# A change to a kernel

A Trainium2 kernel in Tile for eight cores. Each change is traced through the code before it is run; then its result is given, and at the end why.

## The inputs

From the reference program:

~~~python
kernel_name = 'mk_adaln_d1_jaxref_r8_56bee1'
~~~

The reference program's inputs, by name, type and shape, before any split over the cores:

~~~text
L0_attn_x: bfloat16 [1, 2048, 256]
L0_attn_q_w: bfloat16 [256, 256]
L0_attn_k_w: bfloat16 [256, 256]
L0_attn_v_w: bfloat16 [256, 256]
L0_attn_g_w: bfloat16 [256, 256]
L0_attn_out_w: bfloat16 [256, 256]
L0_attn_fc1_w: bfloat16 [256, 1024]
L0_attn_fc1_b: bfloat16 [1024]
L0_attn_fc2_w: bfloat16 [1024, 256]
L0_attn_fc2_b: bfloat16 [256]
L0_attn_retn_norm_w: bfloat16 [256]
L0_attn_final_norm_w: bfloat16 [256]
L0_ffn_gate_w: bfloat16 [16, 256]
L0_ffn_expert_gate_up: bfloat16 [16, 352, 256]
L0_ffn_expert_down: bfloat16 [16, 256, 176]
L0_ffn_shared_gate_up: bfloat16 [1408, 256]
L0_ffn_shared_down: bfloat16 [256, 704]
L0_ffn_shared_gate_vec: bfloat16 [1, 256]
L0_c: bfloat16 [1, 256]
L0_wmod: bfloat16 [256, 1536]
~~~

## The kernel

This version passes the check below.

~~~python
import contextlib
import numpy as np
import ml_dtypes
import concourse.bass as bass
import concourse.tile as tile
from concourse import mybir
AF = mybir.ActivationFunctionType
ALU = mybir.AluOpType
AX = mybir.AxisListType
BF = mybir.dt.bfloat16
F32 = mybir.dt.float32
ALL8 = ("core_a", "core_b", "hbm")
GROUPS = [list(range(8))]
H, DH, T, EPS = 16, 16, 256, 1e-5
def input_shard_spec():
    return {
        "L0_attn_x": (None, ALL8, None),
        "L0_ffn_expert_gate_up": (ALL8, None, None),
        "L0_ffn_expert_down": (ALL8, None, None),
        "L0_ffn_shared_down": (None, ALL8),
    }
def _constants():
    bf = ml_dtypes.bfloat16
    gam = 1.0 - 2.0 ** (-5.0 - np.arange(H, dtype=np.float64))
    angle = 1.0 / 10000.0 ** np.linspace(0.0, 1.0, DH // 2)
    angle = np.concatenate([angle, angle])
    pos = np.arange(2048, dtype=np.float64)
    cos = np.cos(pos[:, None] * angle)
    sin = np.sin(pos[:, None] * angle)
    sgn = np.where(np.arange(DH) < DH // 2, -1.0, 1.0)
    loc = pos % T
    vdec = 0.25 * gam[None, :] ** (-loc[:, None])
    s = (1.0 - gam[None, :] ** (pos[:, None] + 1)) / (1.0 - gam[None, :])
    invf2 = s * gam[None, :] ** (-2.0 * loc[:, None]) / 16.0
    def shard(t):
        return np.ascontiguousarray(t.reshape(8, 2, 128, 32).transpose(0, 2, 1, 3).reshape(8, 128, 64))
    tab = shard(np.concatenate([vdec, invf2], axis=1)).astype(np.float32)
    cs = shard(np.concatenate([cos, sin * sgn], axis=1)).astype(bf).view(np.float32)
    ws = np.zeros((8, 128, 256))
    for r in range(8):
        for rp in range(r):
            for h in range(H):
                for d in range(DH):
                    ws[r, rp * 16 + d, (h // 8) * 128 + (h % 8) * 16 + d] = gam[h] ** (T * (r - rp))
    mine = np.concatenate([tab, cs, np.ascontiguousarray(ws.astype(bf)).view(np.float32)], axis=2)
    ident = np.eye(128)
    causal = (np.arange(128)[None, :] >= np.arange(128)[:, None]).astype(np.float64)
    bd = np.zeros((128, 136))
    for h in range(8):
        bd[h * 16:(h + 1) * 16, h * 17:(h + 1) * 17] = 1.0
    common = np.ascontiguousarray(np.concatenate([ident, causal, bd], axis=1).astype(bf)).view(np.float32)
    qm = np.zeros((128, 2), np.float32)
    par = (np.arange(128) // 16) % 2
    qm[:, 0] = par == 0
    qm[:, 1] = par == 1
    common = np.concatenate([common, qm], axis=1)
    return (np.ascontiguousarray(mine), np.ascontiguousarray(common))
def kernel(tc, ins, outs):
    with tc.manual_schedule():
        _body(tc, ins, outs)
def _body(tc, ins, outs):
    nc = tc.nc
    out = outs[0]
    mine_np, common_np = _constants()
    mine_d = nc.inline_tensor(mine_np, name="c_mine")
    common_d = nc.inline_tensor(common_np, name="c_common")
    def I(n):
        return ins[n]
    def row(n):
        return I(n).rearrange("(a n) -> a n", a=1)
    with tc.sbuf_pool(name="w", bufs=1) as P, tc.sbuf_pool(name="t2", bufs=2) as P2, \
            tc.sbuf_pool(name="t8", bufs=16) as P8, tc.tile_pool(name="dr", bufs=1, space=bass.MemoryType.DRAM) as PD, \
            tc.psum_pool(name="ptp", bufs=2) as PT, tc.psum_pool(name="pmm", bufs=4) as PM, \
            tc.psum_pool(name="pacc", bufs=2) as PA, contextlib.ExitStack() as stack:
        def psT(shape, name, dt=BF):
            return PT.tile(shape, dt, name=name, tag="tp")
        def psM(shape, name):
            return PM.tile(shape, F32, name=name, tag="mm")
        def psA(shape, name):
            return PA.tile(shape, F32, name=name, tag="acc")
        def load(eng, dst, src):
            return eng.dma_start(out=dst, in_=src)
        TT, TS, STT = nc.vector.tensor_tensor, nc.vector.tensor_scalar, nc.vector.scalar_tensor_tensor
        ACT = nc.scalar.activation
        MM = nc.tensor.matmul
        PLT = nc.gpsimd.tensor_tensor
        I32 = mybir.dt.int32
        R2 = range(2)
        def after(b, a):
            tc.add_manual_dep(b.ins, a.ins.name, mybir.DependencyInfo(mybir.DependencyClass.NoSync, mybir.DependencyReason.DATA),
                              reason="order")
        wz = P.tile([128, 512], BF, name="wz")
        nc.vector.memset(wz[:], 0.0)
        ones = P.tile([128, 128], BF, name="ones")
        nc.vector.memset(ones[:], 1.0)
        rows = P.tile([1, 768], BF, name="rows")
        x = P.tile([128, 2, 256], BF, name="x")
        for i in R2:
            load(nc.sync if i == 0 else nc.scalar, x[:, i, :], I("L0_attn_x")[0, i * 128:(i + 1) * 128, :])
        pid = nc.sync.partition_id()
        load(nc.gpsimd, rows[0:1, 0:256], I("L0_c")[:, :])
        load(nc.gpsimd, rows[0:1, 256:512], row("L0_attn_retn_norm_w"))
        load(nc.gpsimd, rows[0:1, 512:768], row("L0_attn_final_norm_w"))
        wmod = P.tile([128, 2, 1536], BF, name="wmod")
        wm = I("L0_wmod").rearrange("(k p) n -> p k n", p=128)
        common = P.tile([128, 198], F32, name="common")
        load(nc.scalar, common[:, 0:64], common_d[:, 0:64])
        load(nc.sync, wmod[:, :, 0:512], wm[:, :, 0:512])
        nc.scalar.preload_act_table(AF.Silu)
        cb16 = common[:, 0:196].bitcast(BF)
        ident, causal, bdm = cb16[:, 0:128], cb16[:, 128:256], cb16[:, 256:392]
        qm = common[:, 196:198]
        w4 = P.tile([128, 2, 1024], BF, name="w4")
        for n, nm in enumerate(["q", "k", "v", "g"]):
            if n == 2:
                cm = P.tile([128, 224], F32, name="cm")
                load(nc.sync, cm[:], mine_d[bass.ds(pid, 1)].rearrange("a p c -> (a p) c"))
                load(nc.sync, common[:, 64:198], common_d[:, 64:198])
            load(nc.sync, w4[:, :, n * 256:(n + 1) * 256], I("L0_attn_%s_w" % nm).rearrange("(k p) n -> p k n", p=128))
        tab = cm[:, 0:64].rearrange("p (i c) -> p i c", i=2)
        cs = cm[:, 64:96].bitcast(BF).rearrange("p (i c) -> p i c", i=2)
        ws = cm[:, 96:224].bitcast(BF)
        egu = I("L0_ffn_expert_gate_up").rearrange("e (g f) h -> (e g) f h", g=2)
        guA = P.tile([128, 4, 256], BF, name="guA")
        load(nc.sync, guA[:], egu[:, 0:128, :].rearrange("q f h -> f q h"))
        guB = P.tile([96, 2, 256], BF, name="guB")
        for e in R2:
            load(nc.sync, guB[48 * e:48 * e + 48], egu[2 * e:2 * e + 2, 128:176, :].rearrange("g f h -> f g h"))
        shg = P.tile([88, 2, 256], BF, name="shg")
        load(nc.sync, shg[:], I("L0_ffn_shared_gate_up").rearrange("(g f) h -> f g h", g=2)[bass.ds(pid * 88, 88)])
        load(nc.sync, wmod[:, :, 512:1536], wm[:, :, 512:1536])
        wout = P.tile([128, 2, 256], BF, name="wout")
        load(nc.sync, wout[:], I("L0_attn_out_w").rearrange("(k p) n -> p k n", p=128))
        fc1 = P.tile([128, 2, 1024], BF, name="fc1")
        fc2 = P.tile([128, 8, 256], BF, name="fc2")
        dn = P.tile([128, 4, 176], BF, name="dn")
        shd = P.tile([128, 2, 88], BF, name="shd")
        b1r = P.tile([128, 1024], BF, name="b1r")
        nc.gpsimd.memset(b1r[:], 0.0)
        b2r = P.tile([1, 256], BF, name="b2r")
        gw = P.tile([17, 256], BF, name="gw")
        def late_loads():
            load(nc.gpsimd, b1r[0:1], row("L0_attn_fc1_b"))
            load(nc.sync, shd[:], I("L0_ffn_shared_down").rearrange("(b p) i -> p b i", p=128))
            load(nc.sync, b2r[:], row("L0_attn_fc2_b"))
            load(nc.sync, gw[0:16], I("L0_ffn_gate_w")[:, :])
            load(nc.sync, dn[:], I("L0_ffn_expert_down").rearrange("e (b p) i -> p (e b) i", p=128))
            load(nc.sync, gw[16:17], I("L0_ffn_shared_gate_vec")[:, :])
        mhalf = P.tile([128, 2], F32, name="mhalf")
        nc.vector.memset(mhalf[:], -0.5)
        onef = P.tile([128, 1], F32, name="onef")
        nc.vector.memset(onef[:], 1.0)
        tiny = P.tile([128, 1], F32, name="tiny")
        nc.vector.memset(tiny[:], 1e-30)
        x1s = P.tile([128, 256], F32, name="x1s")
        root = 16.0 * np.sqrt(EPS)
        hi = float(np.float32(ml_dtypes.bfloat16(root)))
        epss = [P.tile([1, 1], BF, name="eps%d" % j) for j in R2]
        nc.vector.memset(epss[0][:], hi)
        nc.vector.memset(epss[1][:], float(root - hi))
        r8 = P.tile([128, 2, 8], F32, name="r8")
        nc.vector.memset(r8[:], -3.0e38)
        mine2 = P.tile([96, 2, 256], BF, name="mine2")
        nc.vector.memset(mine2[64:96, 1, :], 0.0)
        mine = P.tile([128, 4, 448], BF, name="mine")
        nc.vector.memset(mine[:, :, 440:448], 0.0)
        dummy = psM([128, 512], "dummy")
        for j in range(7):
            MM(dummy[:], lhsT=wz[:, 0:128], rhs=wz[:], start=True, stop=True)
        sall = P.tile([128, 272], BF, name="sall")
        wall = P.tile([128, 8, 4, 448], BF, name="wall")
        dall = P.tile([128, 8, 512], BF, name="dall")
        rall = P.tile([128, 6, 512], BF, name="rall")
        every = [P.tile([128, 8, 256], BF, name="every")]
        ev1 = P.tile([128, 8, 256], BF, name="ev")
        cc = stack.enter_context(tc.collective(
            replica_groups=GROUPS, shared_outs=[sall[:], wall[:], dall[:], rall[:], every[0][:], ev1[:]], sems=8))
        def transpose2(p, src):
            for k in R2:
                nc.tensor.transpose(p[:, k, :], src[:, k * 128:(k + 1) * 128], ident)
        PC = nc.vector.tensor_copy
        mv = P.tile([128, 2, 2], F32, name="mv1")
        sts = [P2.tile([128, 6], F32, name="l1st") for i in R2]
        ves = [P2.tile([128, 1], F32, name="ve1") for i in R2]
        rs1 = P.tile([128, 2], F32, name="rs1")
        for i in R2:
            nc.vector.bn_stats(sts[i][:], x[:, i, :])
            nc.vector.bn_aggr(mv[:, i, :], sts[i][:])
            TS(ves[i][:], mv[:, i, 1:2], EPS, None, op0=ALU.add)
            PLT(rs1[:, i:i + 1], ves[i][:], mhalf[:, 0:1], op=ALU.pow)
        late_loads()
        pcb = psM([128, 2], "pcb")
        for k in R2:
            MM(pcb[:, k:k + 1], lhsT=rows[:, k * 128:(k + 1) * 128], rhs=ones[0:1, 0:1], start=(k == 0), stop=(k == 1), skip_group_check=True)
        scc = P.tile([128, 2], BF, name="scc")
        ACT(scc[:], pcb[:], AF.Silu)
        scb = P.tile([128, 2, 128], BF, name="scb")
        nc.scalar.copy(scb[:], scc[:].unsqueeze(2).to_broadcast([128, 2, 128]))
        mc = P.tile([128, 8], F32, name="mc")
        def column(c, ps=psM):
            pn = ps([128, 2], "wcol")
            for n in R2:
                MM(pn[:, n:n + 1], lhsT=rows[:, 256 * c + n * 128:256 * c + n * 128 + 128], rhs=ones[0:1, 0:1], start=(n == 0),
                   stop=(n == 1), skip_group_check=True)
            PC(mc[:, 2 + 2 * c:4 + 2 * c], pn[:])
        column(1)
        dummy = psM([128, 512], "dummy")
        MM(dummy[:, 0:256], lhsT=wz[:, 0:128], rhs=wz[:, 0:256], start=True, stop=True)
        xh = P.tile([128, 2, 256], BF, name="xh")
        def norm1(i):
            TS(xh[:, i, :], x[:, i, :], mv[:, i, 0:1], rs1[:, i:i + 1], op0=ALU.subtract, op1=ALU.mult)
        norm1(0)
        pc = psM([128, 4], "modc")
        for n in range(4):
            for k in R2:
                MM(pc[:, n:n + 1], lhsT=wmod[:, k, n * 128:(n + 1) * 128], rhs=scc[:, k:k + 1],
                   start=(n == 0 and k == 0), stop=(n == 3 and k == 1), skip_group_check=True)
        xts = []
        ab = P.tile([128, 4], F32, name="ab")
        am = P.tile([128, 4], F32, name="am")
        for i in R2:
            p = psT([128, 2, 128], "xhT")
            if i == 1:
                STT(ab[:, 0:2], pc[:, 2:4], 1.0, mc[:, 4:6], op0=ALU.add, op1=ALU.mult)
                TT(ab[:, 2:4], pc[:, 0:2], mc[:, 4:6], op=ALU.mult)
                ACT(am[:, 0:2], pc[:, 2:4], AF.Identity, bias=onef[:])
                nc.scalar.copy(am[:, 2:4], pc[:, 0:2])
                norm1(1)
            transpose2(p, xh[:, i, :])
            xts.append(p)
            if i == 0:
                MM(dummy[:], lhsT=wz[:, 0:128], rhs=wz[:], start=True, stop=True)
        hT = P.tile([128, 2, 2, 128], BF, name="hT")
        qkb = P.tile([128, 2, 32, 2, 8], BF, name="qkb")
        qk = P.tile([128, 2, 512], BF, name="qk")
        vv = P.tile([128, 2, 16, 17], BF, name="vv")
        sg = P.tile([128, 2, 256], BF, name="sg")
        rst = P.tile([128, 2], F32, name="rst")
        rsq = P.tile([128, 2], F32, name="rsq")
        ss1 = P.tile([128, 2], F32, name="ss1")
        invf = P.tile([128, 2, 16], F32, name="invf")
        pqk, pvg = [], []
        hmT = P.tile([128, 2, 2, 128], BF, name="hmT")
        for i in R2:
            for k in R2:
                TS(hT[:, i, k, :], xts[i][:, k, :], ab[:, k:k + 1], ab[:, 2 + k:3 + k], op0=ALU.mult, op1=ALU.add)
        for k in R2:
            ACT(hmT[:, 0, k, :], xts[0][:, k, :], AF.Identity, bias=am[:, 2 + k:3 + k], scale=am[:, k:k + 1])
        for k in R2:
            TS(hmT[:, 1, k, :], xts[1][:, k, :], am[:, k:k + 1], am[:, 2 + k:3 + k], op0=ALU.mult, op1=ALU.add)
        sqs = []
        for i in R2:
            sq = P2.tile([128, 2, 128], BF, name="sqT")
            TT(sq[:], hmT[:, i], hmT[:, i], op=ALU.mult)
            sqs.append(sq)
        for i in R2:
            pq = psA([128, 512], "pqk")
            for k in R2:
                MM(pq[:], lhsT=hT[:, i, k, :], rhs=w4[:, k, 0:512], start=(k == 0), stop=(k == 1))
            pqk.append(pq)
        def wide(k, g, pt=None):
            pt = psT([128, 448], "wT") if pt is None else pt
            for e in R2:
                nc.tensor.transpose(pt[:, e * 128:(e + 1) * 128], guA[:, 2 * e + g, k * 128:(k + 1) * 128], ident)
            nc.tensor.transpose(pt[:, 256:352], guB[:, g, k * 128:(k + 1) * 128], ident[0:96, 0:96])
            nc.tensor.transpose(pt[:, 352:440], shg[:, g, k * 128:(k + 1) * 128], ident[0:88, 0:88])
            return pt
        def wide_out(k, g, pt, cp=nc.scalar.copy):
            cp(mine[:, k * 2 + g, 0:440], pt[:, 0:440])
        def project_vg(i):
            pv = psM([128, 512], "pvg")
            for k in R2:
                MM(pv[:], lhsT=hT[:, i, k, :], rhs=w4[:, k, 512:1024], start=(k == 0), stop=(k == 1))
            pvg.append(pv)
        project_vg(0)
        pss = psT([128, 2], "pss", F32)
        for i in R2:
            for k in R2:
                MM(pss[:, i:i + 1], lhsT=sqs[i][:, k, :], rhs=ones[:, 0:1], start=(i == 0 and k == 0), stop=(i == 1 and k == 1),
                   skip_group_check=True)
        project_vg(1)
        w00 = wide(0, 0)
        def evac_qk(i):
            nc.scalar.copy(qkb[:, i], pqk[i][:].rearrange("p (h j a) -> p h a j", h=32, a=2))
        def rms1():
            TS(ss1[:], pss[:], 1.0 / 256.0, EPS, op0=ALU.mult, op1=ALU.add)
        def rotary(i):
            q4 = qkb[:, i]
            m1 = P2.tile([128, 32, 16], BF, name="m1")
            m2 = P2.tile([128, 32, 2, 8], BF, name="m2")
            (TT if i == 0 else PLT)(m1[:], q4.rearrange("p h a j -> p h (a j)"), cs[:, i, 0:16].unsqueeze(1).to_broadcast([128, 32, 16]), op=ALU.mult)
            yield
            for par in R2:
                TT(m2[:, :, par, :], q4[:, :, 1 - par, :],
                   cs[:, i, 16 + par * 8:24 + par * 8].unsqueeze(1).to_broadcast([128, 32, 8]), op=ALU.mult)
            yield
            TT(qk[:, i, :], m1[:].rearrange("p h d -> p (h d)"), m2[:].rearrange("p h a j -> p (h a j)"), op=ALU.add)
            yield
            TT(vv[:, i, :, 0:16], pvg[i][:, 0:256].rearrange("p (h d) -> p h d", d=16),
               vdr[:, i].unsqueeze(2).to_broadcast([128, 16, 16]), op=ALU.mult)
            yield
        def silu_g(i):
            ACT(sg[:, i, :], pvg[i][:, 256:512], AF.Silu, scale=rst[:, i:i + 1])
        evac_qk(0)
        evac_qk(1)
        wide_out(0, 0, w00)
        rot = [rotary(0), rotary(1)]
        next(rot[0])
        next(rot[1])
        next(rot[0])
        rms1()
        PLT(rst[:], ss1[:], mhalf[:], op=ALU.pow)
        PLT(vv[:, :, :, 16], tab[:, :, 0:16], rst[:].unsqueeze(2).to_broadcast([128, 2, 16]), op=ALU.mult)
        PLT(invf[:], tab[:, :, 16:32], ss1[:].unsqueeze(2).to_broadcast([128, 2, 16]), op=ALU.mult)
        next(rot[0])
        nc.vector.reciprocal(rsq[:], ss1[:])
        next(rot[1])
        vdr = P.tile([128, 2, 16], F32, name="vdr")
        TT(vdr[:], tab[:, :, 0:16], rsq[:].unsqueeze(2).to_broadcast([128, 2, 16]), op=ALU.mult)
        column(2, psA)
        next(rot[0])
        next(rot[1])
        next(rot[1])
        def send_wall(k):
            inc = cc.remote_dma_broadcast_einops(wall[:, :, 2 * k:2 * k + 2].rearrange("p r a f -> p r (a f)"),
                                                 mine[:, 2 * k:2 * k + 2].rearrange("p a f -> p (a f)"),
                                                 remote_sem=cc.sems[1 + k], repeat="R p f -> S p R f")
            cc.wait_inc(cc.sems[1 + k], inc, acquire=[wall[:, :, 2 * k:2 * k + 2]])
        pSf = psA([128, 512], "pS")
        pS = pSf[0:16, 0:272].rearrange("p (h c) -> p h c", c=17)
        def warm_into(t, n):
            for j in range(n):
                MM(t[:], lhsT=wz[:, 0:128], rhs=wz[:], start=True, stop=True)
        qeos = [P2.tile([128, 2, 2, 128], BF, name="qeo") for i in R2]
        kTs = [P2.tile([128, 2, 128], BF, name="kT") for i in R2]
        As = [P2.tile([128, 4, 2, 2, 128], BF, name="A") for i in R2]
        po = [None, None]
        def state(i):
            for h in range(16):
                MM(pS[:, h, :], lhsT=qk[:, i, 256 + h * 16:272 + h * 16], rhs=vv[:, i, h, :],
                   start=(i == 0 and h == 0), stop=(i == 1 and h == 15), skip_group_check=True)
        def qkT(i):
            pt = psT([128, 4, 128], "qkT")
            for b in range(4):
                nc.tensor.transpose(pt[:, b, :], qk[:, i, b * 128:(b + 1) * 128], ident)
            return pt
        def score_mm(i, pr_):
            psc = psM([128, 2, 2, 128], "psc")
            for hf in R2:
                MM(psc[:, hf], lhsT=kTs[i][32 * pr_:32 * pr_ + 32, hf, :], rhs=qeos[i][32 * pr_:32 * pr_ + 32, hf, :, :],
                   start=(hf == 0), stop=(hf == 1), tile_position=(32 * pr_, 0), skip_group_check=True)
            return psc
        def score(i, pr_, eng):
            mask(i, pr_, eng, score_mm(i, pr_))
        def mask(i, pr_, eng, psc):
            A = As[i]
            if eng == "v":
                TT(A[:, pr_].rearrange("p a b c -> p (a b) c"), psc[:].rearrange("p a b c -> p (a b) c"),
                   causal.unsqueeze(1).to_broadcast([128, 4, 128]), op=ALU.mult)
            else:
                araw = P2.tile([128, 4, 128], BF, name="araw")
                nc.scalar.copy(araw[:], psc[:].rearrange("p a b c -> p (a b) c"))
                nc.gpsimd.affine_select(A[:, pr_].rearrange("p a b c -> p (a b) c"), araw[:], pattern=[[0, 4], [1, 128]],
                                        compare_op=ALU.is_ge, fill=0.0, base=0, channel_multiplier=-1)
        po0f = []
        def new_po(i, n=0):
            t = psA([128, 512], "po")
            warm_into(t, n)
            po0f.append(t)
            po[i] = t[:, 0:272].rearrange("p (h c) -> p h c", c=17)
        def av(i, pr_):
            if po[i] is None:
                new_po(i)
            for hf in R2:
                for par in R2:
                    h = hf * 8 + pr_ * 2 + par
                    MM(po[i][:, h, :], lhsT=As[i][:, pr_, hf, par, :], rhs=vv[:, i, h, :], start=(pr_ == 0 and hf == 0 and par == 0),
                       stop=False, skip_group_check=True)
        def carry(i, st, last):
            for hf in R2:
                dst = po[i][:, hf * 8:hf * 8 + 8, :].rearrange("p h c -> p (h c)")
                for par in R2:
                    MM(dst, lhsT=qeos[i][:, hf, par, :], rhs=st[:, hf, :], start=False, stop=last and hf == 1 and par == 1,
                       skip_group_check=True)
        def warm(n, ps=None):
            d = psT([128, 512], "warm", F32) if ps is None else ps([128, 512], "warm")
            for j in range(n):
                MM(d[:], lhsT=wz[:, 0:128], rhs=wz[:], start=True, stop=True)
        TSQ = lambda i, a, pt: TS(qeos[i][:, :, a, :], pt[:, 0:2, :], qm[:, a:a + 1], None, op0=ALU.mult)
        ASQ = lambda i, a, pt: ACT(qeos[i][:, :, a, :], pt[:, 0:2, :], AF.Copy, scale=qm[:, a:a + 1])
        pt0 = qkT(0)
        nc.scalar.copy(kTs[0][:], pt0[:, 2:4, :])
        ASQ(0, 0, pt0)
        ASQ(0, 1, pt0)
        warm_into(pSf, 4)
        silu_g(0)
        silu_g(1)
        state(0)
        state(1)
        smine = P.tile([16, 272], BF, name="smine")
        nc.scalar.copy(smine[:], pSf[0:16, 0:272])
        p00 = score_mm(0, 0)
        p01 = score_mm(0, 1)
        p02 = score_mm(0, 2)
        pt1 = qkT(1)
        nc.scalar.copy(kTs[1][:], pt1[:, 2:4, :])
        p03 = score_mm(0, 3)
        bd0 = P.tile([128, 2, 136], BF, name="bd0")
        pb = psA([128, 2, 136], "pbd0")
        for hf in R2:
            MM(pb[:, hf, :], lhsT=qk[:, 0, 256 + hf * 128:384 + hf * 128],
               rhs=vv[:, 0, hf * 8:hf * 8 + 8, :].rearrange("p h c -> p (h c)"), start=(hf == 0), stop=(hf == 1), skip_group_check=True)
        mask(0, 0, "v", p00)
        inc = cc.remote_dma_broadcast_einops(sall[:], smine[:], remote_sem=cc.sems[0], repeat="R p f -> S (R p) f")
        cc.wait_inc(cc.sems[0], inc, acquire=[sall[:]])
        nc.gpsimd.memset(fc1[:, 0, 0:1], 0.0)
        load(nc.sync, fc1[:], I("L0_attn_fc1_w").rearrange("(k p) n -> p k n", p=128))
        load(nc.sync, fc2[:], I("L0_attn_fc2_w").rearrange("(k p) n -> p k n", p=128))
        mask(0, 1, "a", p01)
        mask(0, 2, "v", p02)
        new_po(0, 3)
        mask(0, 3, "v", p03)
        TT(bd0[:], pb[:], bdm.unsqueeze(1).to_broadcast([128, 2, 136]), op=ALU.mult)
        ASQ(1, 0, pt1)
        ASQ(1, 1, pt1)
        wide_out(0, 1, wide(0, 1))
        bds = P.tile([128, 2, 136], BF, name="bds")
        pbs = psT([128, 2, 136], "pbds", F32)
        for hf in R2:
            MM(pbs[:, hf, :], lhsT=ws[:, hf * 128:(hf + 1) * 128], rhs=sall[:, hf * 136:(hf + 1) * 136], start=(hf == 0), stop=(hf == 1),
               skip_group_check=True)
        for pr_ in (0, 2, 1):
            av(0, pr_)
        score(1, 0, "a")
        send_wall(0)
        TT(bds[:], pbs[:], bdm.unsqueeze(1).to_broadcast([128, 2, 136]), op=ALU.mult)
        p11 = score_mm(1, 1)
        mask(1, 1, "v", p11)
        p12 = score_mm(1, 2)
        mask(1, 2, "v", p12)
        score(1, 3, "a")
        av(0, 3)
        carry(0, bds, True)
        pc2 = psT([128, 6], "modc2", F32)
        for n, blk in enumerate([6, 7, 8, 9, 10, 11]):
            for k in R2:
                MM(pc2[:, n:n + 1], lhsT=wmod[:, k, blk * 128:(blk + 1) * 128], rhs=scb[:, k, 0:1],
                   start=(n == 0 and k == 0), stop=(n == 5 and k == 1), skip_group_check=True)
        mc2 = P.tile([128, 6], F32, name="mc2")
        new_po(1, 1)
        for pr_ in (0, 1, 2, 3):
            av(1, pr_)
        carry(1, bd0, False)
        carry(1, bds, True)
        ab2 = P.tile([128, 2], F32, name="ab2")
        gbc = P.tile([128, 2], F32, name="gbc")
        sgn = P.tile([128, 2], F32, name="sgn")
        def gates():
            TS(ab2[:], mc2[:, 2:4], 1.0, None, op0=ALU.add)
            yield
            TS(sgn[:], mc2[:, 4:6], 0.0, 2.0, op0=ALU.is_ge, op1=ALU.mult)
            yield
            STT(gbc[:], mc2[:, 4:6], -1.0, mc2[:, 4:6], op0=ALU.mult, op1=ALU.max)
            yield
            TS(sgn[:], sgn[:], 1.0, None, op0=ALU.subtract)
            yield
            STT(gbc[:], gbc[:], 0.25, sgn[:], op0=ALU.max, op1=ALU.mult)
            yield
        osg = P.tile([128, 2, 256], BF, name="osg")
        ys = [P2.tile([128, 256], BF, name="y") for i in R2]
        yT = P.tile([128, 2, 2, 128], BF, name="yT")
        def norm(i):
            o3 = osg[:, i, :].rearrange("p (h d) -> p h d", d=16)
            sq = P2.tile([128, 16, 17], F32, name="sq")
            ACT(sq[:], po[i][:], AF.Square, scale=0.25)
            nc.scalar.copy(o3, po[i][:, :, 0:16])
            yield
            PLT(osg[:, i, :], osg[:, i, :], sg[:, i, :], op=ALU.mult)
            yield
            a = P2.tile([128, 16], F32, name="na")
            nc.vector.tensor_reduce(a[:], sq[:, :, 0:16], axis=AX.X, op=ALU.add)
            den = P2.tile([128, 16], F32, name="nden")
            TT(den[:], sq[:, :, 16], invf[:, i, :], op=ALU.max)
            yield
            STT(a[:], den[:], 16.0 * EPS, a[:], op0=ALU.mult, op1=ALU.add)
            yield
            y = P2.tile([128, 16], F32, name="ny")
            t = P2.tile([128, 16], F32, name="nt")
            u = P2.tile([128, 16], F32, name="nu")
            TS(y[:].bitcast(I32), a[:].bitcast(I32), -0.5, 1597463007.0, op0=ALU.mult, op1=ALU.add)
            oy = P2.tile([128, 16, 16], F32, name="noy")
            PLT(oy[:], o3, y[:].unsqueeze(2).to_broadcast([128, 16, 16]), op=ALU.mult)
            yield
            TT(t[:], y[:], y[:], op=ALU.mult)
            yield
            TT(u[:], t[:], a[:], op=ALU.mult)
            yield
            TS(t[:], u[:], 0.375, -1.25, op0=ALU.mult, op1=ALU.add)
            yield
            TT(t[:], t[:], u[:], op=ALU.mult)
            yield
            STT(ys[i][:].rearrange("p (h d) -> p h d", d=16), t[:].unsqueeze(2).to_broadcast([128, 16, 16]), 1.875, oy[:],
                op0=ALU.add, op1=ALU.mult)
            yield
        pf = [[None, None], [None, None]]
        def bias1(i):
            for hf in R2:
                pf[i][hf] = psM([128, 4, 128], "pf1")
                for f4 in range(4):
                    f = hf * 4 + f4
                    MM(pf[i][hf][:, f4, :], lhsT=b1r[:, f * 128:(f + 1) * 128], rhs=ones[:], start=(f4 == 0), stop=False,
                       skip_group_check=True)
        dns = P.tile([128, 4, 128], BF, name="dns")
        dnr = P.tile([128, 2, 2, 48], BF, name="dnr")
        shs = P.tile([128, 2, 88], BF, name="shs")
        def scale_dn(b):
            d4 = dn[:].rearrange("p (e b) j -> p e b j", e=2)[:, :, b, :]
            nc.gpsimd.tensor_scalar(dns[:].rearrange("p (e b) j -> p e b j", e=2)[:, :, b, :], d4[:, :, 0:128], gbc[:, b:b + 1],
                                    None, op0=ALU.mult)
            yield
            ACT(dnr[:, b], d4[:, :, 128:176], AF.Copy, scale=gbc[:, b:b + 1])
            ACT(shs[:, b, :], shd[:, b, :], AF.Copy, scale=gbc[:, b:b + 1])
            yield
        sd0, sd1 = scale_dn(0), scale_dn(1)
        n0, n1 = norm(0), norm(1)
        pxs, xn, base = [], [], [None, None]
        rs3 = P.tile([128, 2], F32, name="rs3")
        gar = P.tile([128, 256], F32, name="gar")
        grb = P.tile([128, 256], BF, name="grb")
        b2g = P.tile([1, 256], BF, name="b2g")
        grr = P.tile([128, 4, 12, 128], BF, name="grr")
        dmine = P.tile([128, 512], BF, name="dmine")
        def spill(q):
            nc.gpsimd.tensor_copy(grr[:, q].rearrange("p t (r c) -> p t r c", c=16),
                                  wall[:, :, q, 256:448].rearrange("p r (t c) -> p t r c", c=16))
        def basis(i):
            base[i] = P2.tile([128, 256], F32, name="base")
            op_ = PLT if i == 0 else TT
            op_(base[i][:], (x1s[:] if i == 0 else pxs[1][:, 0:256]), gar[:], op=ALU.mult)
            yield
            op_(base[i][:], base[i][:], x[:, i, :], op=ALU.add)
            yield
        def down_T():
            pt = psT([128, 4, 128], "wT")
            for q in range(4):
                nc.tensor.transpose(pt[:, q, :], dns[:, q, :], ident)
            nc.scalar.copy(dmine[:], pt[:].rearrange("p q c -> p (q c)"))
            pt = psT([96, 2, 2, 128], "wT")
            for b in R2:
                nc.tensor.transpose(pt[:, 0, b, :], dnr[:, b].rearrange("p e j -> p (e j)"), ident)
                nc.tensor.transpose(pt[0:88, 1, b, :], shs[:, b, :], ident)
            PC(mine2[:, 0, :], pt[:, 0].rearrange("p b c -> p (b c)"))
            PC(mine2[0:88, 1, :], pt[0:88, 1].rearrange("p b c -> p (b c)"))
        def send_down():
            i1 = cc.remote_dma_broadcast_einops(dall[:], dmine[:], remote_sem=cc.sems[3], repeat="R p f -> S p R f")
            cc.wait_inc(cc.sems[3], i1, acquire=[dall[:]])
            i2 = cc.remote_dma_broadcast_einops(rall[:], mine2[:].rearrange("p a c -> p (a c)"), remote_sem=cc.sems[4],
                                                repeat="R (j p) f -> S (R p) j f", sizes={"p": 16})
            cc.wait_inc(cc.sems[4], i2, acquire=[rall[:]])
        def attn_out(i):
            px = psA([128, 257], "px")
            for k in R2:
                MM(px[:, k * 128:(k + 1) * 128], lhsT=hmT[:, i, k, :], rhs=ident, start=(k == 0), stop=False, skip_group_check=True)
            for e in epss:
                MM(px[:, 256:257], lhsT=ones[0:1], rhs=e[:], start=False, stop=False, skip_group_check=True)
            pxs.append(px)
            yield
            pt = psT([128, 2, 128], "yT")
            transpose2(pt, ys[i])
            PC(yT[:, i], pt[:])
            yield
            for k in R2:
                MM(px[:, 0:256], lhsT=yT[:, i, k, :], rhs=wout[:, k, :], start=False, stop=(k == 1), skip_group_check=True)
            yield
        def resid(i):
            junk = P2.tile([128, 257], BF, name="junk")
            ss = P2.tile([128, 1], F32, name="ss3")
            ACT(junk[:], pxs[i][:], AF.Square, scale=1.0 / 16.0, accum_out=ss[:])
            if i == 0:
                nc.scalar.copy(x1s[:], pxs[0][:, 0:256])
            yield
            PLT(rs3[:, i:i + 1], ss[:], mhalf[:, 0:1], op=ALU.pow)
            yield
        def rms3(i):
            n = P2.tile([128, 256], BF, name="xn")
            if i == 0:
                TS(n[:], pxs[0][:, 0:256], rs3[:, i:i + 1], None, op0=ALU.mult)
            else:
                ACT(n[:], pxs[i][:, 0:256], AF.Copy, scale=rs3[:, i:i + 1])
            xn.append(n)
        fc2g = P.tile([128, 8, 256], BF, name="fc2g")
        def fold2(f):
            TT(fc2g[:, f:f + 2, :], fc2[:, f:f + 2, :], grb[:].unsqueeze(1).to_broadcast([128, 2, 256]), op=ALU.mult)
        xnT = P.tile([128, 2, 2, 128], BF, name="xnT")
        def xnTp(i):
            if i == 0:
                pts = [psT([128, 128], "xnT") for k in R2]
                for k in R2:
                    nc.tensor.transpose(pts[k][:], xn[0][:, k * 128:(k + 1) * 128], ident)
                TS(xnT[:, 0, 0, :], pts[0][:], mc[:, 6:7], None, op0=ALU.mult)
                TS(xnT[:, 0, 1, :], pts[1][:], mc[:, 7:8], None, op0=ALU.mult)
                return
            pt = PM.tile([128, 2, 128], BF, name="xnT", tag="mm")
            transpose2(pt, xn[i])
            for k in R2:
                ACT(xnT[:, i, k, :], pt[:, k, :], AF.Copy, scale=mc[:, 6 + k:7 + k])
        ge = P.tile([128, 2, 8, 128], BF, name="ge")
        p2s = []
        def ffn1(i, hfs=R2, act=True):
            for hf in hfs:
                for f4 in range(4):
                    f = hf * 4 + f4
                    for k in R2:
                        MM(pf[i][hf][:, f4, :], lhsT=fc1[:, k, f * 128:(f + 1) * 128], rhs=xnT[:, i, k, :],
                           start=False, stop=(f4 == 3 and k == 1), skip_group_check=True)
                if act:
                    ACT(ge[:, i, hf * 4:hf * 4 + 4, :], pf[i][hf][:], AF.Gelu_apprx_tanh)
        def ffn2(i, hfs=R2):
            if 0 in hfs:
                p2s.append(psA([128, 256], "p2"))
            p2 = p2s[i]
            for hf in hfs:
                for f in range(4 * hf, 4 * hf + 4):
                    MM(p2[:], lhsT=ge[:, i, f, :], rhs=fc2g[:, f, :], start=(f == 0), stop=(f == 7))
                if hf == 0:
                    MM(p2[:], lhsT=ones[0:1], rhs=b2g[:], start=False, stop=False)
        xo = P.tile([128, 2, 256], F32, name="xo")
        xh2 = P.tile([128, 2, 256], BF, name="xh2")
        h2T = P.tile([128, 2, 2, 128], BF, name="h2T")
        mv2 = P.tile([128, 2, 2], F32, name="mv2")
        rs2 = P.tile([128, 2], F32, name="rs2")
        def ln2(i):
            TT(xo[:, i, :], p2s[i][:], base[i][:], op=ALU.add)
            yield
            st = P2.tile([128, 6], F32, name="l2st")
            nc.vector.bn_stats(st[:], xo[:, i, :])
            yield
            nc.vector.bn_aggr(mv2[:, i, :], st[:])
            yield
            ve2 = P2.tile([128, 1], F32, name="ve2")
            TS(ve2[:], mv2[:, i, 1:2], EPS, None, op0=ALU.add)
            PLT(rs2[:, i:i + 1], ve2[:], mhalf[:, 0:1], op=ALU.pow)
            yield
            TS(xh2[:, i, :], xo[:, i, :], mv2[:, i, 0:1], rs2[:, i:i + 1], op0=ALU.subtract, op1=ALU.mult)
            yield
        def x2T(i):
            if i == 0:
                pts = [psT([128, 128], "x2T") for k in R2]
                for k in R2:
                    nc.tensor.transpose(pts[k][:], xh2[:, 0, k * 128:(k + 1) * 128], ident)
                TS(h2T[:, 0, 0, :], pts[0][:], ab2[:, 0:1], mc2[:, 0:1], op0=ALU.mult, op1=ALU.add)
                ACT(h2T[:, 0, 1, :], pts[1][:], AF.Identity, bias=mc2[:, 1:2], scale=ab2[:, 1:2])
                return
            pt = psT([128, 2, 128], "x2T")
            transpose2(pt, xh2[:, i, :])
            for k in R2:
                yield
                ACT(h2T[:, i, k, :], pt[:, k, :], AF.Identity, bias=mc2[:, k:k + 1], scale=ab2[:, k:k + 1])
            yield
        lgp = [None, None]
        def logits(i):
            lgp[i] = psA([128, 17], "lg")
            for k in R2:
                MM(lgp[i][:], lhsT=h2T[:, i, k, :], rhs=gT[:, k, :], start=(k == 0), stop=(k == 1))
        next(n0)
        next(n0)
        next(n1)
        g_ = gates()
        started = []
        for _ in range(3):
            next(n0)
            if not started:
                PC(mc2[:], pc2[:])
                started.append(1)
            next(g_)
        next(n1)
        a0, a1 = attn_out(0), attn_out(1)
        next(a0)
        for g in R2:
            wide_out(1, g, wide(1, g))
        for _ in n0:
            next(g_, None)
        next(n1)
        pg = psM([128, 512], "modg")
        warm_into(pg, 1)
        for k in R2:
            MM(pg[:, 0:256], lhsT=scb[:, k, :], rhs=wmod[:, k, 512:768], start=(k == 0), stop=(k == 1))
        gsg = P.tile([128, 256], F32, name="gsg")
        ACT(gsg[:], pg[:, 0:256], AF.Sign, bias=tiny[:])
        gab = P.tile([128, 256], F32, name="gab")
        next(sd0)
        send_wall(1)
        next(a0)
        next(a0)
        pt = psT([128, 2, 18], "gT")
        for k in R2:
            nc.tensor.transpose(pt[:, k, 0:17], gw[:, k * 128:(k + 1) * 128], ident[0:17, 0:17])
        gT = P.tile([128, 2, 17], BF, name="gT")
        bias1(0)
        next(n1)
        next(a1)
        bias1(1)
        q0, q1 = resid(0), resid(1)
        next(q0)
        next(q0)
        ACT(gab[:], pg[:, 0:256], AF.Abs)
        nc.scalar.copy(gT[:], pt[:, :, 0:17])
        for _ in range(5):
            next(n1)
        rms3(0)
        STT(gar[:], gab[:], 0.25, gsg[:], op0=ALU.max, op1=ALU.mult)
        for _ in n1:
            pass
        nc.scalar.copy(grb[:], gar[:])
        next(sd0)
        next(sd1)
        nc.scalar.preload_act_table(AF.Gelu_apprx_tanh)
        for _ in basis(0):
            pass
        xnTp(0)
        TT(b2g[:], b2r[:], gar[0:1, :], op=ALU.mult)
        fold2(0)
        next(a1)
        ffn1(0)
        next(a1)
        fold2(2)
        fold2(4)
        fold2(6)
        next(q1)
        next(q1)
        next(sd1)
        ffn2(0)
        l0, l1 = ln2(0), ln2(1)
        rms3(1)
        xnTp(1)
        next(l0)
        next(l0)
        next(l0)
        next(l0)
        down_T()
        send_down()
        for q in range(4):
            spill(q)
        ffn1(1, (0,))
        next(l0)
        b1_ = basis(1)
        next(b1_)
        ffn1(1, (1,), False)
        for _ in x2T(0):
            pass
        ACT(ge[:, 1, 4:8, :], pf[1][1][:], AF.Gelu_apprx_tanh)
        next(b1_)
        logits(0)
        nc.scalar.preload_act_table(AF.Silu)
        fin = P.tile([128, 2, 256], BF, name="fin")
        cwb = P.tile([128, 2, 19, 128], BF, name="cwb")
        cwd = [PD.tile([17, 128], BF, name="cwd%d" % i) for i in R2]
        cwTs = [P2.tile([17, 128], BF, name="cwT") for i in R2]
        groups = [("f", r) for r in range(0, 8, 2)] + [("r", 0), ("r", 3), ("s", 0), ("s", 3)]
        def route(i):
            lgs = P2.tile([128, 17], F32, name="lgs")
            PC(lgs[:], lgp[i][:])
            yield
            t8 = P2.tile([128, 8], F32, name="t8")
            nc.vector.max(t8[:], lgs[:, 0:16])
            zz = P2.tile([128, 17], F32, name="zz")
            PC(zz[:, 16:17], lgs[:, 16:17])
            yield
            TS(zz[:, 0:16], lgs[:, 0:16], t8[:, 0:1], None, op0=ALU.subtract)
            th = P2.tile([128, 17], F32, name="th")
            ACT(th[:], zz[:], AF.Tanh, scale=0.5)
            PC(r8[:, i, 0:4], t8[:, 0:4])
            yield
            mr = P2.tile([128, 16], F32, name="mr")
            nc.vector.match_replace(mr[:], r8[:, i, :], lgs[:, 0:16], 3.0e38)
            yield
            om = P2.tile([128, 16], F32, name="om")
            TS(om[:], th[:, 0:16], -1.0, 1.0, op0=ALU.mult, op1=ALU.add)
            msk = P2.tile([128, 16], F32, name="msk")
            TS(msk[:], mr[:], 2.9e38, None, op0=ALU.is_ge)
            yield
            nc.vector.reciprocal(om[:], om[:])
            cw = P2.tile([128, 17], BF, name="cw")
            TS(cw[:, 16:17], th[:, 16:17], 0.5, 0.5, op0=ALU.mult, op1=ALU.add)
            yield
            STT(om[:], th[:, 0:16], 1.0, om[:], op0=ALU.add, op1=ALU.mult)
            yield
            dl = P2.tile([128, 16], F32, name="dl")
            s4 = P2.tile([128, 1], F32, name="s4")
            nc.vector.tensor_tensor_reduce(dl[:], om[:], msk[:], op0=ALU.mult, op1=ALU.add, scale=1.0, scalar=0.0, accum_out=s4[:])
            yield
            nc.vector.reciprocal(s4[:], s4[:])
            yield
            TS(cw[:, 0:16], dl[:], s4[:], None, op0=ALU.mult)
            yield cw
        def spread_T(i, cw):
            pt = psT([17, 128], "cwT")
            nc.tensor.transpose(pt[:], cw[:], ident)
            return pt
        def spread(i, pt):
            nc.scalar.copy(cwTs[i][:], pt[:])
            eng = nc.sync
            eng.dma_start(out=cwd[i][:, :], in_=cwTs[i][:])
            flat = cwd[i][:, :].rearrange("e t -> (e t)")
            for a, b in ((0, 8), (8, 17)):
                eng.dma_start(out=cwb[:, i, a:b, :].rearrange("p e t -> p (e t)"),
                              in_=flat[a * 128:b * 128].unsqueeze(0).to_broadcast([128, (b - a) * 128]))
            eng.dma_start(out=cwb[:, i, 17:19, :].rearrange("p e t -> p (e t)"),
                          in_=flat[0:2048].rearrange("(r c) -> r c", r=8).unsqueeze(1).to_broadcast([8, 16, 256]))
        hhs, sus, accs, cnts = {}, {}, {}, [[0, 0], [0, 0]]
        def gate_up(n_):
            i, (kind, a) = n_ // 8, groups[n_ % 8]
            n = 4 if kind == "f" else 3
            pgu = [psM([128, 4, 128], "pg%d" % g) for g in R2]
            for g in R2:
                for t in range(n):
                    for k in R2:
                        if kind == "f":
                            l = wall[:, a + t // 2, k * 2 + g, (t % 2) * 128:(t % 2) * 128 + 128]
                        else:
                            l = grr[:, k * 2 + g, (0 if kind == "r" else 6) + a + t, :]
                        MM(pgu[g][:, t, :], lhsT=l, rhs=h2T[:, i, k, :], start=(t == 0 and k == 0),
                           stop=(t == n - 1 and k == 1), skip_group_check=True)
            yield
            sl = P2.tile([128, 4, 128], BF, name="sl")
            ACT(sl[:, 0:n], pgu[0][:, 0:n], AF.Silu)
            yield
            su = P8.tile([128, 4, 128], BF, name="su")
            TT(su[:, 0:n], sl[:, 0:n], pgu[1][:, 0:n], op=ALU.mult)
            sus[n_] = su
            yield
        def weigh(n_, eng=nc.vector):
            i, (kind, a) = n_ // 8, groups[n_ % 8]
            n = 4 if kind == "f" else 3
            hh = sus[n_]
            if kind == "f":
                c = cwb[:, i, 2 * a:2 * a + 4, :]
            else:
                ci = 16 if kind == "s" else (17 if a == 0 else 18)
                c = cwb[:, i, ci:ci + 1, :].to_broadcast([128, 3, 128])
            eng.tensor_tensor(hh[:, 0:n], sus[n_][:, 0:n], c, op=ALU.mult)
            hhs[n_] = hh
        def down(n_, cols=(0, 1)):
            i, (kind, a) = n_ // 8, groups[n_ % 8]
            if i not in accs:
                accs[i] = [psA([128, 128], "macc%d" % c) if c == 0 else PT.tile([128, 128], F32, name="macc1", tag="tp") for c in R2]
            n = 4 if kind == "f" else 3
            for c in cols:
                for t in range(n):
                    if kind == "f":
                        o = (t % 2) * 256 + c * 128
                        w = dall[:, a + t // 2, o:o + 128]
                    else:
                        o = (0 if kind == "r" else 256) + c * 128
                        w = rall[:, a + t, o:o + 128]
                    MM(accs[i][c][:], lhsT=hhs[n_][:, t, :], rhs=w, start=(cnts[i][c] == 0), stop=(cnts[i][c] == 27))
                    cnts[i][c] += 1
        def finish(i, cols=(0, 1)):
            for c in cols:
                TT(fin[:, i, c * 128:c * 128 + 128], accs[i][c][:], xo[:, i, c * 128:c * 128 + 128], op=ALU.add)
            sl_ = slice(cols[0] * 128, cols[-1] * 128 + 128)
            dst = (every[0] if i == 0 else ev1)[:, :, sl_]
            sem = cc.sems[5 + i + cols[0]]
            inc = cc.remote_dma_broadcast_einops(dst, fin[:, i, sl_], remote_sem=sem, repeat="R p f -> S p R f")
            cc.wait_inc(sem, inc, acquire=[dst])
            if cols[-1] == 1:
                nc.sync.dma_start(out=out[0].rearrange("(r i p) h -> i p r h", p=128, i=2)[i], in_=(every[0] if i == 0 else ev1)[:])
        rt = [route(0), route(1)]
        cws = [None, None]
        def steps(i, n):
            for _ in range(n):
                v = next(rt[i], None)
                cws[i] = v if v is not None else cws[i]
        gu = [gate_up(n_) for n_ in range(16)]
        def go(*a):
            for n_ in a:
                next(gu[n_], None)
        go(0)
        steps(0, 5)
        go(1)
        ffn2(1)
        go(0)
        steps(0, 2)
        go(1)
        steps(0, 3)
        go(0)
        pcw = spread_T(0, cws[0])
        spread(0, pcw)
        go(2)
        go(1)
        next(l1)
        go(2)
        next(l1)
        go(3)
        next(l1)
        next(l1)
        go(2)
        go(3)
        next(l1)
        go(4)
        go(4)
        go(3, 4)
        xt1 = x2T(1)
        next(xt1)
        go(5)
        next(xt1)
        go(5)
        next(xt1)
        go(6)
        logits(1)
        go(5, 6)
        steps(1, 2)
        go(7, 7)
        steps(1, 1)
        go(6)
        dq = 0
        def downs(n):
            global_dq = dq
            for k in range(global_dq, global_dq + n):
                down(k)
                if k == 7:
                    finish(0)
            return global_dq + n
        go(8)
        steps(1, 1)
        weigh(0)
        steps(1, 1)
        go(7)
        go(8)
        steps(1, 2)
        weigh(1)
        steps(1, 1)
        dq = downs(1)
        go(8)
        steps(1, 1)
        go(9)
        dq = downs(1)
        steps(1, 1)
        go(9)
        weigh(2)
        weigh(3)
        go(9)
        go(10)
        pcw = spread_T(1, cws[1])
        spread(1, pcw)
        dq = downs(1)
        go(10)
        weigh(4)
        go(10)
        dq = downs(2)
        go(11, 11)
        weigh(5)
        weigh(6)
        go(11)
        dq = downs(1)
        go(12, 12)
        weigh(7)
        go(12)
        dq = downs(2)
        go(13, 13)
        weigh(8)
        weigh(9)
        weigh(10, nc.gpsimd)
        weigh(12, nc.gpsimd)
        go(13)
        weigh(13, nc.gpsimd)
        dq = downs(2)
        go(14, 14)
        go(14)
        weigh(11)
        dq = downs(1)
        go(15, 15)
        weigh(14)
        go(15)
        weigh(15)
        while dq < 13:
            down(dq)
            dq += 1
        for c in R2:
            for k in range(13, 16):
                down(k, (c,))
            finish(1, (c,))
~~~

## The check

Each version is built for the chip and then run in the instruction-level simulator with its race detector on. The run must end, and the outputs must be finite and agree with the reference within bounds. A version can fail by a data race, a semaphore race, a deadlock, NaN or inf, wrong values, a read of memory that it has not written, or a refusal by the build. The simulator fills memory that was never written with NaN and refuses most reads of bytes that still belong to an earlier tile. Tile gives a tile its slot at its first write; tiles of one tag take their slots in the order in which the code first writes them, while other ready work may be reordered; a deadlock over slots is found when the kernel is built.

## Change 1, to the kernel above

~~~diff
--- before.py
+++ after.py
@@ -565,7 +565,7 @@
                 MM(px[:, 256:257], lhsT=ones[0:1], rhs=e[:], start=False, stop=False, skip_group_check=True)
             pxs.append(px)
             yield
-            pt = psT([128, 2, 128], "yT")
+            pt = PM.tile([128, 2, 128], BF, name="yT", tag="mm")
             transpose2(pt, ys[i])
             PC(yT[:, i], pt[:])
             yield
@@ -666,13 +666,11 @@
         next(n0)
         next(n1)
         g_ = gates()
-        started = []
-        for _ in range(3):
-            next(n0)
-            if not started:
-                PC(mc2[:], pc2[:])
-                started.append(1)
-            next(g_)
+        next(n0)
+        next(n0)
+        PC(mc2[:], pc2[:])
+        next(n0)
+        next(g_)
         next(n1)
         a0, a1 = attn_out(0), attn_out(1)
         next(a0)
@@ -681,16 +679,16 @@
         for _ in n0:
             next(g_, None)
         next(n1)
+        next(a0)
         pg = psM([128, 512], "modg")
-        warm_into(pg, 1)
         for k in R2:
             MM(pg[:, 0:256], lhsT=scb[:, k, :], rhs=wmod[:, k, 512:768], start=(k == 0), stop=(k == 1))
         gsg = P.tile([128, 256], F32, name="gsg")
         ACT(gsg[:], pg[:, 0:256], AF.Sign, bias=tiny[:])
         gab = P.tile([128, 256], F32, name="gab")
+        ACT(gab[:], pg[:, 0:256], AF.Abs)
         next(sd0)
         send_wall(1)
-        next(a0)
         next(a0)
         pt = psT([128, 2, 18], "gT")
         for k in R2:
@@ -703,21 +701,18 @@
         q0, q1 = resid(0), resid(1)
         next(q0)
         next(q0)
-        ACT(gab[:], pg[:, 0:256], AF.Abs)
+        next(n1)
+        next(n1)
+        STT(gar[:], gab[:], 0.25, gsg[:], op0=ALU.max, op1=ALU.mult)
+        nc.scalar.copy(grb[:], gar[:])
+        nc.scalar.preload_act_table(AF.Gelu_apprx_tanh)
         nc.scalar.copy(gT[:], pt[:, :, 0:17])
-        for _ in range(5):
-            next(n1)
         rms3(0)
-        STT(gar[:], gab[:], 0.25, gsg[:], op0=ALU.max, op1=ALU.mult)
-        for _ in n1:
-            pass
-        nc.scalar.copy(grb[:], gar[:])
-        next(sd0)
-        next(sd1)
-        nc.scalar.preload_act_table(AF.Gelu_apprx_tanh)
         for _ in basis(0):
             pass
         xnTp(0)
+        for _ in n1:
+            pass
         TT(b2g[:], b2r[:], gar[0:1, :], op=ALU.mult)
         fold2(0)
         next(a1)
@@ -726,6 +721,8 @@
         fold2(2)
         fold2(4)
         fold2(6)
+        next(sd0)
+        next(sd1)
         next(q1)
         next(q1)
         next(sd1)
~~~

### Trace

1. The diff, hunk by hunk.
- `attn_out`: the tile `yT` leaves `psT` (pool `ptp`, tag `tp`, 2 slots) for pool `pmm`, tag `mm`, 4 slots. Shape [128, 2, 128] in BF is 512 bytes.
- `gates` start: the loop over `n0` and `g_` is unrolled, with one `next(g_)` where there were three, and `PC(mc2[:], pc2[:])` after two steps of `n0`.
- `pg`: the second `next(a0)` moves ahead of it, `warm_into(pg, 1)` goes, and the `AF.Abs` read of `pg` moves up.
- After `resid(0)`: `n1` steps, `gar`, `grb`, the Gelu preload, the `gT` copy and `rms3(0)` are reordered. The rest of `n1` runs after `xnTp(0)`.
- `next(sd0)` and `next(sd1)` move behind `fold2(6)`.

2. Generator `norm` has ten yields. `n0` is advanced 2 + 3 times, then `for _ in n0` yields five more, the tenth writing `ys[0]`. `gates` has five yields: `ab2`, `sgn`, `gbc`, `sgn - 1`, `gbc`. It gets 1 + 5 calls, so its fifth step runs inside that loop. `mc2` is written before the first of them. The first reader of `gbc`, `next(sd0)`, comes later. This hunk closes.

3. Is `ys[0]` written before the moved `next(a0)` transposes it? That call sits behind `for _ in n0`, so `STT(ys[i][:]...` has already been issued, and Tile orders the read behind it. The third `next(a0)` adds `wout` after `send_wall(1)`, and `resid(0)` reads `px` afterwards. The count of `a0` stays three.

4. `n1`: one call at the start, one before `a0`, one after the `n0` loop, one after `bias1(0)`, two in the changed block, then `for _ in n1` takes steps 7 to 10. `ys[1]` is therefore written before the second `next(a1)`, whose transposes read it. The values are in order.

5. `pg` without its warm matmul: `start=(k == 0)` still opens columns 0 to 255, and `gsg` and `gab` read only `pg[:, 0:256]`. Nothing unwritten is read. `gar` follows both, `grb` follows `gar`, and `b2g`, `basis(0)` and `fold2(0)` follow those. `ones` and `b1r` are untouched.

6. `sd0` is stepped once before `send_wall(1)` and once after `fold2(6)`. `sd1` is stepped there and once more before `ffn2(0)`. `down_T()` reads `dns`, `dnr` and `shs` later still, so this closes. The `Copy` activations now follow the Gelu preload; the Trainium skill says copy is filler in every shipped table set.

7. Operand rules for the moved tile: transposes of BF into a BF PSUM tile, unit step and even runs of 128 elements, read by `PC` on the Vector engine into SBUF. Each element lands at its own address under the Trainium skill's PSUM page. The move is legal in form; `xnTp(1)` already makes a BF tile in the same tag.

8. Tag `tp` now: `wT` (1,0), `wT` (1,1), `gT`, then two `xnT` tiles. `gT` takes the slot of `wT` (1,0), which `wide_out` has read. The first `xnT` tile needs `wT` (1,1), also read; the second needs `gT`, whose `nc.scalar.copy(gT[:], pt[:, :, 0:17])` is written before `xnTp(0)`. Fewer tiles pass through this tag, so there is no trouble here.

9. Tag `mm`, four slots, call them a to d. The last `psc` tiles are read by `mask(1, ...)` before this stretch. First writes in code order are then:
- `yT` for i=0 takes a; `PC(yT[:, i], pt[:])` frees it.
- `pg` takes b; `Sign` and `Abs` free it, and both are written before `bias1`.
- `bias1(0)`: `pf[0][0]` takes c and `pf[0][1]` takes d.
- `bias1(1)`: `pf[1][0]` takes a, since `yT` for i=0 is done; `pf[1][1]` takes b, since `pg` is done.

At this point a to d hold the four `pf` tiles, each filled by `MM(... start=(f4 == 0), stop=False)`.

10. What frees a `pf` tile? The last accessor is `ACT(ge[:, i, hf * 4:hf * 4 + 4, :], pf[i][hf][:], AF.Gelu_apprx_tanh)` in `ffn1`, or the separate Gelu for `pf[1][1]`. The earliest is in `ffn1(0)`, after its matmuls into `pf[0][0]`.

11. The next first write in tag `mm` is `yT` for i=1. The order in the code is `fold2(0)`, `next(a1)`, `ffn1(0)`, `next(a1)`. The first `next(a1)` of all stood between `bias1(0)` and `bias1(1)` and made `px`. This one is therefore the second, which runs `transpose2(pt, ys[i])`. It comes before `ffn1(0)`.

So the transpose into `yT` needs a fifth slot while four `pf` tiles are live. It waits for the Gelu over `pf[0][0]`; that Gelu waits for `ffn1(0)`'s matmuls; and those stand behind the transpose on the same TensorE queue. That is a cycle if the queue keeps code order. In the earlier text `yT` for i=1 used tag `tp`, where the `xnT` tiles had been read by the two `TS` writes of `xnT`, so no such wait arose.

12. Could the matmuls of `ffn1(0)` be pulled ahead of the blocked transpose? They depend on `xnT`, `fc1` and an already placed `pf`, not on `yT`, so a scheduler free to reorder could place them first and break the cycle. `kernel` runs `_body` inside `with tc.manual_schedule():`, which by its name fixes the order as written, but its body is not printed. Strict order was also checked over other PSUM reuses: `pc2` is read before `wT` (1,1), `po` is read by `next(n0)` and `next(n1)` before each `px`, and each `gate_up` pair is read before the pair two later. Every one of those reuses has its release written earlier, so no printed line of the passing kernel relies on reordering. The doubt about `manual_schedule` remains.

13. Weighing. Data order, generator counts, operand rules and sends hold. The one fault is the fifth live tile in tag `mm` at the second `next(a1)`, ahead of `ffn1(0)`. With order kept as written it arises on every schedule, and the build would report it as a slot deadlock before any simulation. The remaining chance is that ready matmuls pass the waiting transpose. The forecast is a deadlock.

Verdict before the run: it deadlocks (chance of passing: 25 in 100).

### Result

The version deadlocked.

~~~text
concourse.bass_interp.DeadlockException: Deadlock detected!
Tile yT_667 (needed by I-668, InstMatmult from kernel.py::180) is waiting for a slot of tag 'mm' of pool 'pmm' (bufs=4); all of that tag's slots are held by pf1_608, pf1_613, pf1_624, pf1_629.
If the tiles on a line above must be live at the same time, raise bufs= for their tag or give some of them another tag.
Core 0, ins I-669, InstMatmult from kernel.py::180 deadlocked waiting for instruction I-668, InstMatmult from kernel.py::180 to start in instruction I-669
Core 0, ins I-670, InstTensorCopy from kernel.py::570 deadlocked waiting for instruction I-669, InstMatmult from kernel.py::180 to complete in instruction I-670
Core 0, ins I-670, InstTensorCopy from kernel.py::570 deadlocked waiting for instruction I-668, InstMatmult from kernel.py::180 to complete in instruction I-670
Core 0, ins I-671, InstMatmult from kernel.py::614 deadlocked waiting for instruction I-669, InstMatmult from kernel.py::180 to start in instruction I-671
Core 0, ins I-672, InstMatmult from kernel.py::614 deadlocked waiting for instruction I-671, InstMatmult from kernel.py::614 to start in instruction I-672
Core 0, ins I-673, InstMatmult from kernel.py::614 deadlocked waiting for instruction I-672, InstMatmult from kernel.py::614 to start in instruction I-673
Core 0, ins I-675, InstMatmult from kernel.py::614 deadlocked waiting for instruction I-674, InstMatmult from concourse/kernel
~~~

## Trying a fix

Step 11 found it: yT_667 waits in tag 'mm' while pf1_608, pf1_613, pf1_624 and pf1_629 hold all four slots, and I-671 at line 614 waits behind I-669. The second `next(a1)` must follow `ffn1(0)`, whose Gelu frees a slot; this keeps the tile move.

~~~diff
--- before.py
+++ after.py
@@ -716,6 +716,6 @@
         TT(b2g[:], b2r[:], gar[0:1, :], op=ALU.mult)
         fold2(0)
+        ffn1(0)
         next(a1)
-        ffn1(0)
         next(a1)
         fold2(2)
~~~

`ffn1(0)` needs only `xnT`, `fc1` and the placed `pf[0]` tiles, so its matmuls and both Gelu activations no longer stand behind the transpose. `yT` then takes the slot of `pf[0][0]`, and `xnTp(1)` can take that of `pf[0][1]`. Both remaining steps of `a1` still precede `next(q1)`, and `ys[1]` is already written. The remaining risk is a different fault in the reordered block that the deadlock hid; its data order and slot counts hold on a recount. Chance of passing: 88 in 100.

The patched version passed the check.

The run confirms that the build finds a slot order and that the check passes; the patched version was not run on a chip. The swap cures the fault for the check and keeps `yT` in tag `mm` for both values of `i`. It gives up placing the second `yT` transposes ahead of `ffn1(0)`. Sending the i = 1 tile through `psT` would be another place to mend. No hunk was tested alone.

## Why change 1 failed

The rule comes from the code and the message: a tile needs a free slot of its tag at its first write, and under `tc.manual_schedule()` the TensorE work here keeps the written order, so the reader that frees the slot must not depend on TensorE work written behind that write. Before the change, `yT` drew from tag `tp`, whose earlier tiles had their last readers written ahead of it.

On a chip. The build stops while the instructions are being ordered, so no program exists and nothing reaches a chip.

The trace in hindsight. Steps 9 to 11 decided it, and they hold. Step 12 left open whether the ready `ffn1(0)` matmuls could pass the blocked transpose, since the body of `manual_schedule` is not printed; the message settles it against that. That step's inference from the name was a guess that held. Its survey of the passing kernel left out one reuse in tag `mm`: there `bias1(1)` needs the slot of `pg` for `pf[1][1]`, while `ACT(gab[:], pg[:, 0:256], AF.Abs)` is written later. That needs no reordering on TensorE, because this reader runs on the Scalar engine and waits for no matmul written behind `bias1(1)`. Step 9's letters for the slots are the trace's own; the message confirms only that four `pf1` tiles hold them. The patched version passed with every other hunk in place, which supports the closing of those hunks together, not one by one.

To carry over. When a PSUM tile is moved to another tag in a manually scheduled kernel, list for each use which tiles of that tag are still live at its first write, and whether the last reader that must free a slot can run without any work queued behind that write on the same engine. A last reader written earlier is the simple case; one written later on another engine is safe too if it does not wait for such work. Here the i = 0 use was safe and the i = 1 use was not.
